# A change to a kernel

A Trainium2 kernel in Tile. Each change is traced through the code before it is run; then its result is given, and at the end why.

## The inputs

From the reference program:

~~~python
kernel_name = 'mk_seq_preln_d1_jaxref_r8_549cf1'
_drawn_inputs = setup_inputs
def setup_inputs(seed: int=0):
    np.random.seed(seed)
    _w = jnp.asarray
    def _L0_attn_setup():
        import jax, jax.numpy as jnp
        import numpy as np
        EPS = 1e-05
        HEADS = 16
        DIM_HEAD = 64
        SCALE = DIM_HEAD ** (-0.5)
        def _layernorm(x, g, b):
            mu = jnp.mean(x, axis=-1, keepdims=True)
            var = jnp.var(x, axis=-1, keepdims=True)
            return (x - mu) * jax.lax.rsqrt(var + EPS) * g + b
        key = jax.random.key(seed)
        ks = jax.random.split(key, 4)
        b, n, dim = (2, 256, 128)
        inner = HEADS * DIM_HEAD
        x = jax.random.normal(ks[0], (b, n, dim), dtype=jnp.float32)
        Wq = jax.random.normal(ks[1], (dim, inner), dtype=jnp.float32) * dim ** (-0.5)
        Wkv = jax.random.normal(ks[2], (dim, 2 * DIM_HEAD), dtype=jnp.float32) * dim ** (-0.5)
        Wo = jax.random.normal(ks[3], (inner, dim), dtype=jnp.float32) * inner ** (-0.5)
        return {'x': x, 'ln1_g': jnp.ones((dim,), jnp.float32), 'ln1_b': jnp.zeros((dim,), jnp.float32), 'Wq': Wq, 'Wkv': Wkv, 'Wo': Wo, 'ln2_g': jnp.ones((dim,), jnp.float32), 'ln2_b': jnp.zeros((dim,), jnp.float32)}
    _L0_attn_in = _L0_attn_setup()
    def _L0_ffn_setup():
        import jax, jax.numpy as jnp
        import numpy as np
        H = 128
        F = 512
        E = 8
        TOP_K = 2
        B, S = (1, 256)
        key = jax.random.key(seed)
        k0, k1, k2, k3 = jax.random.split(key, 4)
        hidden_states = jax.random.normal(k0, (B, S, H), dtype=jnp.float32)
        gate_w = jax.random.normal(k1, (E, H), dtype=jnp.float32) * 0.02
        gate_up_w = jax.random.normal(k2, (E, 2 * F, H), dtype=jnp.float32) * 0.02
        down_w = jax.random.normal(k3, (E, H, F), dtype=jnp.float32) * 0.02
        return {'hidden_states': hidden_states, 'gate_w': gate_w, 'gate_up_w': gate_up_w, 'down_w': down_w}
    _L0_ffn_in = _L0_ffn_setup()
    _d = {'L0_attn_x': _L0_attn_in['x'], 'L0_attn_ln1_g': _L0_attn_in['ln1_g'], 'L0_attn_ln1_b': _L0_attn_in['ln1_b'], 'L0_attn_Wq': _L0_attn_in['Wq'], 'L0_attn_Wkv': _L0_attn_in['Wkv'], 'L0_attn_Wo': _L0_attn_in['Wo'], 'L0_attn_ln2_g': _L0_attn_in['ln2_g'], 'L0_attn_ln2_b': _L0_attn_in['ln2_b'], 'L0_ffn_gate_w': _L0_ffn_in['gate_w'], 'L0_ffn_gate_up_w': _L0_ffn_in['gate_up_w'], 'L0_ffn_down_w': _L0_ffn_in['down_w']}
    _x0 = _d['L0_attn_x']
    _d['L0_attn_x'] = jax.random.normal(jax.random.fold_in(jax.random.key(seed), 1), (4, 512, 128), dtype=_x0.dtype)
    del _x0
    return _d
def setup_inputs(seed=0):
    import zlib
    import numpy as np
    out = dict(_drawn_inputs(seed))
    spreads = {'L0_attn_ln1_g': (1.0, 0.2),
     'L0_attn_ln1_b': (0.0, 0.1),
     'L0_attn_ln2_g': (1.0, 0.2),
     'L0_attn_ln2_b': (0.0, 0.1)}
    factors = {'L0_ffn_gate_w': 8.0, 'L0_ffn_gate_up_w': 8.0, 'L0_ffn_down_w': 8.0}
    for name, (base, spread) in spreads.items():
        noise = np.random.default_rng([zlib.crc32(name.encode()), seed]).standard_normal(out[name].shape)
        drawn = base * np.exp(spread * noise) if base else spread * noise
        out[name] = jnp.asarray(drawn.astype(out[name].dtype))
    for name, factor in factors.items():
        out[name] = (out[name] * factor).astype(out[name].dtype)
    return out
~~~

## The kernel

This version passes the check below.

~~~python
from contextlib import ExitStack
import concourse.bass as bass
import concourse.tile as tile
from concourse import mybir
from concourse.masks import make_identity
from concourse._compat import with_exitstack
F32 = mybir.dt.float32
AF = mybir.ActivationFunctionType
ALU = mybir.AluOpType
AX = mybir.AxisListType
EPS = 1e-05
HEADS = 16
DH = 64
SCALE = DH ** (-0.5)
@with_exitstack
def tile_attention_then_moe(
    ctx: ExitStack,
    tc: tile.TileContext,
    x: bass.AP,
    g1: bass.AP,
    b1: bass.AP,
    wq: bass.AP,
    wkv: bass.AP,
    wo: bass.AP,
    g2: bass.AP,
    b2: bass.AP,
    gate_t: bass.AP,
    gu_t: bass.AP,
    down_t: bass.AP,
    out: bass.AP,
):
    nc = tc.nc
    P = 128
    B, S, D = x.shape
    NT = S // P
    NP = HEADS // 2
    E, F2 = gu_t.shape[1:]
    F = F2 // 2
    NF = F // P
    const = ctx.enter_context(tc.tile_pool(name="const", bufs=1))
    p2 = ctx.enter_context(tc.tile_pool(name="p2", bufs=2))
    p1 = ctx.enter_context(tc.tile_pool(name="p1", bufs=1))
    p4 = ctx.enter_context(tc.tile_pool(name="p4", bufs=4))
    p3 = ctx.enter_context(tc.tile_pool(name="p3", bufs=3))
    small = ctx.enter_context(tc.tile_pool(name="small", bufs=4))
    ps_sc = ctx.enter_context(tc.tile_pool(name="ps_sc", bufs=2, space=bass.MemoryType.PSUM))
    ps_tp = ctx.enter_context(tc.tile_pool(name="ps_tp", bufs=3, space=bass.MemoryType.PSUM))
    ps_av = ctx.enter_context(tc.tile_pool(name="ps_av", bufs=1, space=bass.MemoryType.PSUM))
    xs = []
    for b in range(B):
        xb = const.tile([P, NT, D], F32, tag=f"x{b}", name=f"x{b}")
        nc.sync.dma_start(xb, x[b].rearrange("(c p) d -> p c d", p=P))
        xs.append(xb)
    g1_sb = const.tile([P, 1], F32, tag="g1", name="g1_sb")
    b1_sb = const.tile([P, 1], F32, tag="b1", name="b1_sb")
    nc.scalar.dma_start(g1_sb, g1.rearrange("(p o) -> p o", o=1))
    nc.scalar.dma_start(b1_sb, b1.rearrange("(p o) -> p o", o=1))
    wkk = const.tile([P, 2, DH], F32, tag="wkk", name="wkk")
    wv = const.tile([P, DH], F32, tag="wv", name="wv")
    for j in range(2):
        nc.scalar.dma_start(wkk[:, j, :], wkv[:, 0:DH])
    nc.scalar.dma_start(wv, wkv[:, DH : 2 * DH])
    wq_sb = const.tile([P, NP, P], F32, tag="wq", name="wq_sb")
    nc.scalar.dma_start(wq_sb, wq.rearrange("d (c i) -> d c i", i=P))
    wo_sb = const.tile([P, NP, D], F32, tag="wo", name="wo_sb")
    nc.sync.dma_start(wo_sb, wo.rearrange("(c p) d -> p c d", p=P))
    g2_sb = const.tile([P, D], F32, tag="g2", name="g2_sb")
    b2_sb = const.tile([P, D], F32, tag="b2", name="b2_sb")
    nc.sync.dma_start(g2_sb, g2.partition_broadcast(P))
    nc.sync.dma_start(b2_sb, b2.partition_broadcast(P))
    gate_sb = const.tile([P, E], F32, tag="gate", name="gate_sb")
    nc.sync.dma_start(gate_sb, gate_t)
    gu_sb, down_sb = [], []
    for e in range(E):
        w = const.tile([P, F2], F32, tag=f"gu{e}", name=f"gu{e}")
        nc.sync.dma_start(w, gu_t[:, e, :])
        gu_sb.append(w)
        w = const.tile([P, NF, D], F32, tag=f"down{e}", name=f"down{e}")
        nc.sync.dma_start(w, down_t[:, e])
        down_sb.append(w)
    ident = const.tile([P, P], F32, tag="ident", name="ident")
    make_identity(nc, ident)
    neg_half = const.tile([P, NT], F32, tag="neg_half", name="neg_half")
    nc.gpsimd.memset(neg_half, -0.5)
    rank = const.tile([P, NT, E], F32, tag="rank", name="rank")
    for e in range(E):
        nc.gpsimd.memset(rank[:, :, e : e + 1], float(E - e))
    def normalize(dst, src, tag):
        st = small.tile([P, NT, 6], F32, tag="st", name=f"st_{tag}")
        mv = small.tile([P, NT, 2], F32, tag="mv", name=f"mv_{tag}")
        for c in range(NT):
            nc.vector.bn_stats(st[:, c, :], src[:, c, :])
        for c in range(NT):
            nc.vector.bn_aggr(mv[:, c, :], st[:, c, :])
        ve = small.tile([P, NT], F32, tag="ve", name=f"ve_{tag}")
        nc.vector.tensor_scalar_add(ve, mv[:, :, 1], EPS)
        rstd = small.tile([P, NT], F32, tag="rstd", name=f"rstd_{tag}")
        nc.gpsimd.tensor_tensor(rstd, ve, neg_half, ALU.pow)
        for c in range(NT):
            nc.vector.tensor_scalar(
                dst[:, c, :], src[:, c, :], mv[:, c, 0:1], rstd[:, c : c + 1],
                ALU.subtract, ALU.mult,
            )
    def project(b):
        y = p2.tile([P, NT, D], F32, tag="ln", name=f"y_{b}")
        normalize(y, xs[b], f"a{b}")
        xn = p2.tile([P, NT, D], F32, tag="ln", name=f"xn_{b}")
        normalize(xn, y, f"b{b}")
        tp = ps_tp.tile([P, NT, P], F32, tag="tp", name=f"tp_x_{b}")
        for c in range(NT):
            nc.tensor.transpose(tp[:, c, :], xn[:, c, :], ident)
        xnT = p2.tile([P, NT, P], F32, tag="xnT", name=f"xnT_{b}")
        nc.vector.tensor_scalar(xnT, tp, g1_sb, b1_sb, ALU.mult, ALU.add)
        xnT_flat = xnT.rearrange("p c t -> p (c t)")
        kp = ps_tp.tile([P, S], F32, tag="tp", name=f"kp_{b}")
        nc.tensor.matmul(kp, wkk.rearrange("p j d -> p (j d)"), xnT_flat, start=True, stop=True)
        kT = p2.tile([P, S], F32, tag="kT", name=f"kT_{b}")
        nc.scalar.copy(kT, kp)
        vp = ps_tp.tile([P, NT, DH], F32, tag="tp", name=f"vp_{b}")
        for c in range(NT):
            nc.tensor.matmul(vp[:, c, :], xnT[:, c, :], wv, start=True, stop=True)
        v = p2.tile([P, NT, DH], F32, tag="v", name=f"v_{b}")
        nc.vector.tensor_copy(v, vp)
        qT = p2.tile([P, NP, S], F32, tag="qT", name=f"qT_{b}")
        for c in range(0, NP, 2):
            qp = ps_sc.tile([P, 2, S], F32, tag="sc", name=f"qp_{b}_{c}")
            for j in range(2):
                nc.tensor.matmul(qp[:, j, :], wq_sb[:, c + j, :], xnT_flat, start=True, stop=True)
            if c % 4 == 0:
                nc.scalar.mul(qT[:, c : c + 2, :], qp, SCALE)
            else:
                nc.vector.tensor_scalar_mul(qT[:, c : c + 2, :], qp, SCALE)
        return qT, kT, v
    def attend(b, p, qT, kT, v, oT):
        exT = p2.tile([P, 2, NT, S], F32, tag="exT", name=f"exT_{b}_{p}")
        for t in range(NT):
            sc = ps_sc.tile([P, 2, S], F32, tag="sc", name=f"sc_{b}_{p}_{t}")
            for j in range(2):
                half = slice(j * DH, (j + 1) * DH)
                nc.tensor.matmul(
                    sc[:, j, :], qT[half, p, t * P : (t + 1) * P], kT[half, :],
                    start=True, stop=True,
                )
            nmax = small.tile([P, 2], F32, tag="nmax", name=f"nmax_{b}_{p}_{t}")
            nc.vector.tensor_reduce(nmax, sc, AX.X, ALU.max, negate=True)
            ex = p4.tile([P, 2, S], F32, tag="ex", name=f"ex_{b}_{p}_{t}")
            den = small.tile([P, 2], F32, tag="den", name=f"den_{b}_{p}_{t}")
            for j in range(2):
                nc.scalar.activation(
                    ex[:, j, :], sc[:, j, :], AF.Exp, bias=nmax[:, j : j + 1],
                    accum_out=den[:, j : j + 1],
                )
            rden = small.tile([P, 2], F32, tag="rden", name=f"rden_{b}_{p}_{t}")
            nc.vector.reciprocal(rden, den)
            for j in range(2):
                nc.gpsimd.tensor_scalar_mul(ex[:, j, :], ex[:, j, :], rden[:, j : j + 1])
            for j in range(2):
                tp = ps_tp.tile([P, NT, P], F32, tag="tp", name=f"tp_{b}_{p}_{t}_{j}")
                for c in range(NT):
                    nc.tensor.transpose(tp[:, c, :], ex[:, j, c * P : (c + 1) * P], ident)
                at = exT[:, j, :, t * P : (t + 1) * P]
                if j == 0 and t % 2 == 0:
                    nc.scalar.copy(at, tp)
                else:
                    nc.vector.tensor_copy(at, tp)
        av = ps_av.tile([P, S], F32, tag="av", name=f"av_{b}_{p}")
        for c in range(NT):
            for j in range(2):
                nc.tensor.matmul(
                    av[j * DH : (j + 1) * DH, :], v[:, c, :], exT[:, j, c, :],
                    start=(c == 0), stop=(c == NT - 1),
                )
        nc.scalar.copy(oT[:, p, :], av)
    def output(b, oT, y):
        for t in range(NT):
            yp = ps_tp.tile([P, D], F32, tag="tp", name=f"yp_{b}_{t}")
            for c in range(NP):
                last = nc.tensor.matmul(
                    yp, oT[:, c, t * P : (t + 1) * P], wo_sb[:, c, :],
                    start=(c == 0), stop=(c == NP - 1),
                )
            nc.scalar.copy(y[:, t, :], yp)
        return last
    def between(b, y):
        yn = p2.tile([P, NT, D], F32, tag="ln", name=f"yn_{b}")
        normalize(yn, y, f"c{b}")
        nc.gpsimd.tensor_tensor(yn, yn, g2_sb.unsqueeze(1).to_broadcast([P, NT, D]), ALU.mult)
        nc.gpsimd.tensor_tensor(yn, yn, b2_sb.unsqueeze(1).to_broadcast([P, NT, D]), ALU.add)
        nc.gpsimd.tensor_tensor(xs[b], xs[b], yn, ALU.add)
        hn = p2.tile([P, NT, D], F32, tag="ln", name=f"hn_{b}")
        normalize(hn, xs[b], f"d{b}")
        tp = ps_tp.tile([P, NT, P], F32, tag="tp", name=f"tp_h_{b}")
        for c in range(NT):
            nc.tensor.transpose(tp[:, c, :], hn[:, c, :], ident)
        hT = const.tile([P, NT, P], F32, tag=f"hT{b}", name=f"hT_{b}")
        nc.vector.tensor_copy(hT, tp)
        return hT
    def route(b, hT):
        def t1(what):
            return small.tile([P, NT], F32, tag=what, name=f"{what}_{b}")
        def t8(what):
            return small.tile([P, NT, E], F32, tag=what, name=f"{what}_{b}")
        def wide(a):
            return a.unsqueeze(2).to_broadcast([P, NT, E])
        def first_largest(a, what):
            m, eq, r, hit = t1("m_" + what), t8("eq_" + what), t1("r_" + what), t8("hit_" + what)
            nc.vector.tensor_reduce(m, a, AX.X, ALU.max)
            nc.vector.tensor_tensor(eq, a, wide(m), ALU.is_equal)
            nc.vector.tensor_tensor(eq, eq, rank, ALU.mult)
            nc.vector.tensor_reduce(r, eq, AX.X, ALU.max)
            nc.vector.tensor_tensor(hit, eq, wide(r), ALU.is_equal)
            return hit
        lp = ps_tp.tile([P, NT, E], F32, tag="tp", name=f"lp_{b}")
        for c in range(NT):
            nc.tensor.matmul(lp[:, c, :], hT[:, c, :], gate_sb, start=True, stop=True)
        lmax, lg, pr, ssum, rsum = t1("lmax"), t8("lg"), t8("pr"), t1("ssum"), t1("rsum")
        nc.vector.tensor_reduce(lmax, lp, AX.X, ALU.max)
        nc.vector.tensor_tensor(lg, lp, wide(lmax), ALU.subtract)
        nc.scalar.activation(pr, lg, AF.Exp)
        nc.vector.tensor_reduce(ssum, pr, AX.X, ALU.add)
        nc.vector.reciprocal(rsum, ssum)
        nc.vector.tensor_tensor(pr, pr, wide(rsum), ALU.mult)
        hit1 = first_largest(pr, "a")
        rest = t8("rest")
        nc.vector.scalar_tensor_tensor(rest, hit1, -2.0, pr, ALU.mult, ALU.add)
        hit2 = first_largest(rest, "b")
        top, tsum, trec = t8("top"), t1("tsum"), t1("trec")
        nc.vector.tensor_tensor(top, hit1, hit2, ALU.add)
        nc.vector.tensor_tensor(top, top, pr, ALU.mult)
        nc.vector.tensor_reduce(tsum, top, AX.X, ALU.add)
        nc.vector.reciprocal(trec, tsum)
        comb = const.tile([P, NT, E], F32, tag=f"comb{b}", name=f"comb_{b}")
        nc.vector.tensor_tensor(comb, top, wide(trec), ALU.mult)
        return comb
    def experts(b, hT, comb):
        hT_flat = hT.rearrange("p c t -> p (c t)")
        for e in range(E):
            act = p2.tile([P, NF, S], F32, tag="exT", name=f"act_{b}_{e}")
            for f in range(NF):
                gu = ps_sc.tile([P, 2, S], F32, tag="sc", name=f"gu_{b}_{e}_{f}")
                for j in range(2):
                    at = j * F + f * P
                    nc.tensor.matmul(
                        gu[:, j, :], gu_sb[e][:, at : at + P], hT_flat, start=True, stop=True
                    )
                ge = p3.tile([P, S], F32, tag="ge", name=f"ge_{b}_{e}_{f}")
                nc.scalar.activation(ge, gu[:, 0, :], AF.Gelu)
                nc.vector.tensor_tensor(act[:, f, :], ge, gu[:, 1, :], ALU.mult)
            dn = ps_tp.tile([P, NT, D], F32, tag="tp", name=f"dn_{b}_{e}")
            for c in range(NT):
                for f in range(NF):
                    nc.tensor.matmul(
                        dn[:, c, :], act[:, f, c * P : (c + 1) * P], down_sb[e][:, f, :],
                        start=(f == 0), stop=(f == NF - 1),
                    )
            for c in range(NT):
                nc.vector.scalar_tensor_tensor(
                    xs[b][:, c, :], dn[:, c, :], comb[:, c, e : e + 1], xs[b][:, c, :],
                    ALU.mult, ALU.add,
                )
        nc.sync.dma_start(out[b].rearrange("(c p) d -> p c d", p=P), xs[b])
    hTs, combs, last = [], [], None
    qkv = project(0)
    for b in range(B):
        y = p2.tile([P, NT, D], F32, tag="y", name=f"y_at_{b}")
        oT = p1.tile([P, NP, S], F32, tag="oT", name=f"oT_{b}")
        for p in range(NP):
            attend(b, p, *qkv, oT)
            if p == NP // 2 and b + 1 < B:
                ahead = project(b + 1)
        last = output(b, oT, y)
        if b + 1 < B:
            qkv = ahead
        hTs.append(between(b, y))
        combs.append(route(b, hTs[b]))
    with tc.issue_after(last.ins):
        for b in range(B):
            experts(b, hTs[b], combs[b])
_OUT = ((4, 512, 128), "float32")
def kernel(**inputs):
    import numpy as _np
    import concourse.bacc as _bacc
    import concourse.tile as _tile
    from concourse import mybir as _mybir
    from concourse.bass_utils import run_bass_kernel_spmd as _run
    def given(name):
        return _np.asarray(inputs["L0_" + name])
    gate_up, down = given("ffn_gate_up_w"), given("ffn_down_w")
    E, D, F = down.shape
    laid = {
        "x": given("attn_x"),
        "ln1_g": given("attn_ln1_g"),
        "ln1_b": given("attn_ln1_b"),
        "wq": given("attn_Wq"),
        "wkv": given("attn_Wkv"),
        "wo": given("attn_Wo"),
        "ln2_g": given("attn_ln2_g"),
        "ln2_b": given("attn_ln2_b"),
        "gate_t": given("ffn_gate_w").T,
        "gate_up_t": gate_up.transpose(2, 0, 1),
        "down_t": down.transpose(0, 2, 1).reshape(E, F // 128, 128, D).transpose(2, 0, 1, 3),
    }
    nc = _bacc.Bacc("TRN2", target_bir_lowering=False, num_devices=1)
    arrays, args = {}, []
    for name, a in laid.items():
        a = _np.ascontiguousarray(a)
        arrays[f"in_{name}_dram"] = a
        args.append(nc.dram_tensor(f"in_{name}_dram", a.shape, _mybir.dt.from_np(a.dtype), kind="ExternalInput").ap())
    args.append(nc.dram_tensor("out_0_dram", _OUT[0], _mybir.dt.from_np(_np.dtype(_OUT[1])), kind="ExternalOutput").ap())
    with _tile.TileContext(nc) as tc:
        tile_attention_then_moe(tc, *args)
    r = _run(nc, [arrays], core_ids=[0])
    return r.results[0]["out_0_dram"]
~~~

## The check

Each version is built for the chip and then run in the instruction-level simulator with its race detector on. The run must end, and the outputs must be finite and agree with the reference within bounds. A version can fail by a data race, a semaphore race, a deadlock, NaN or inf, wrong values, a read of memory that it has not written, or a refusal by the build. The simulator fills memory that was never written with NaN and refuses most reads of bytes that still belong to an earlier tile. Tile gives a tile its slot at its first write; tiles of one tag take their slots in the order in which the code first writes them, while other ready work may be reordered; a deadlock over slots is found when the kernel is built.

## Change 1, to the kernel above

~~~diff
--- before.py
+++ after.py
@@ -12,6 +12,7 @@
 HEADS = 16
 DH = 64
 SCALE = DH ** (-0.5)
+TURN = 3
 @with_exitstack
 def tile_attention_then_moe(
     ctx: ExitStack,
@@ -40,7 +41,7 @@
     const = ctx.enter_context(tc.tile_pool(name="const", bufs=1))
     p2 = ctx.enter_context(tc.tile_pool(name="p2", bufs=2))
     p1 = ctx.enter_context(tc.tile_pool(name="p1", bufs=1))
-    p4 = ctx.enter_context(tc.tile_pool(name="p4", bufs=4))
+    p5 = ctx.enter_context(tc.tile_pool(name="p5", bufs=5))
     p3 = ctx.enter_context(tc.tile_pool(name="p3", bufs=3))
     small = ctx.enter_context(tc.tile_pool(name="small", bufs=4))
     ps_sc = ctx.enter_context(tc.tile_pool(name="ps_sc", bufs=2, space=bass.MemoryType.PSUM))
@@ -104,65 +105,76 @@
     def project(b):
         y = p2.tile([P, NT, D], F32, tag="ln", name=f"y_{b}")
         normalize(y, xs[b], f"a{b}")
+        yield
         xn = p2.tile([P, NT, D], F32, tag="ln", name=f"xn_{b}")
         normalize(xn, y, f"b{b}")
+        yield
         tp = ps_tp.tile([P, NT, P], F32, tag="tp", name=f"tp_x_{b}")
         for c in range(NT):
             nc.tensor.transpose(tp[:, c, :], xn[:, c, :], ident)
         xnT = p2.tile([P, NT, P], F32, tag="xnT", name=f"xnT_{b}")
         nc.vector.tensor_scalar(xnT, tp, g1_sb, b1_sb, ALU.mult, ALU.add)
         xnT_flat = xnT.rearrange("p c t -> p (c t)")
+        yield
         kp = ps_tp.tile([P, S], F32, tag="tp", name=f"kp_{b}")
         nc.tensor.matmul(kp, wkk.rearrange("p j d -> p (j d)"), xnT_flat, start=True, stop=True)
         kT = p2.tile([P, S], F32, tag="kT", name=f"kT_{b}")
         nc.scalar.copy(kT, kp)
+        yield
         vp = ps_tp.tile([P, NT, DH], F32, tag="tp", name=f"vp_{b}")
         for c in range(NT):
             nc.tensor.matmul(vp[:, c, :], xnT[:, c, :], wv, start=True, stop=True)
         v = p2.tile([P, NT, DH], F32, tag="v", name=f"v_{b}")
         nc.vector.tensor_copy(v, vp)
+        yield
         qT = p2.tile([P, NP, S], F32, tag="qT", name=f"qT_{b}")
-        for c in range(0, NP, 2):
-            qp = ps_sc.tile([P, 2, S], F32, tag="sc", name=f"qp_{b}_{c}")
-            for j in range(2):
-                nc.tensor.matmul(qp[:, j, :], wq_sb[:, c + j, :], xnT_flat, start=True, stop=True)
-            if c % 4 == 0:
-                nc.scalar.mul(qT[:, c : c + 2, :], qp, SCALE)
+        for c in range(NP):
+            qp = ps_tp.tile([P, S], F32, tag="tp", name=f"qp_{b}_{c}")
+            nc.tensor.matmul(qp, wq_sb[:, c, :], xnT_flat, start=True, stop=True)
+            if c % 2 == 0:
+                nc.scalar.mul(qT[:, c, :], qp, SCALE)
             else:
-                nc.vector.tensor_scalar_mul(qT[:, c : c + 2, :], qp, SCALE)
-        return qT, kT, v
-    def attend(b, p, qT, kT, v, oT):
-        exT = p2.tile([P, 2, NT, S], F32, tag="exT", name=f"exT_{b}_{p}")
-        for t in range(NT):
-            sc = ps_sc.tile([P, 2, S], F32, tag="sc", name=f"sc_{b}_{p}_{t}")
-            for j in range(2):
-                half = slice(j * DH, (j + 1) * DH)
-                nc.tensor.matmul(
-                    sc[:, j, :], qT[half, p, t * P : (t + 1) * P], kT[half, :],
-                    start=True, stop=True,
-                )
-            nmax = small.tile([P, 2], F32, tag="nmax", name=f"nmax_{b}_{p}_{t}")
-            nc.vector.tensor_reduce(nmax, sc, AX.X, ALU.max, negate=True)
-            ex = p4.tile([P, 2, S], F32, tag="ex", name=f"ex_{b}_{p}_{t}")
-            den = small.tile([P, 2], F32, tag="den", name=f"den_{b}_{p}_{t}")
-            for j in range(2):
-                nc.scalar.activation(
-                    ex[:, j, :], sc[:, j, :], AF.Exp, bias=nmax[:, j : j + 1],
-                    accum_out=den[:, j : j + 1],
-                )
-            rden = small.tile([P, 2], F32, tag="rden", name=f"rden_{b}_{p}_{t}")
-            nc.vector.reciprocal(rden, den)
-            for j in range(2):
-                nc.gpsimd.tensor_scalar_mul(ex[:, j, :], ex[:, j, :], rden[:, j : j + 1])
-            for j in range(2):
-                tp = ps_tp.tile([P, NT, P], F32, tag="tp", name=f"tp_{b}_{p}_{t}_{j}")
-                for c in range(NT):
-                    nc.tensor.transpose(tp[:, c, :], ex[:, j, c * P : (c + 1) * P], ident)
-                at = exT[:, j, :, t * P : (t + 1) * P]
-                if j == 0 and t % 2 == 0:
-                    nc.scalar.copy(at, tp)
-                else:
-                    nc.vector.tensor_copy(at, tp)
+                nc.vector.tensor_scalar_mul(qT[:, c, :], qp, SCALE)
+            if c == NP - 1:
+                qkv[b] = qT, kT, v
+            yield
+    def scores(b, p, t):
+        qT, kT, _ = qkv[b]
+        sc = ps_sc.tile([P, 2, S], F32, tag="sc", name=f"sc_{b}_{p}_{t}")
+        for j in range(2):
+            half = slice(j * DH, (j + 1) * DH)
+            nc.tensor.matmul(
+                sc[:, j, :], qT[half, p, t * P : (t + 1) * P], kT[half, :], start=True, stop=True
+            )
+        return sc
+    def weigh(b, p, t, sc):
+        nmax = small.tile([P, 2], F32, tag="nmax", bufs=6, name=f"nmax_{b}_{p}_{t}")
+        nc.vector.tensor_reduce(nmax, sc, AX.X, ALU.max, negate=True)
+        ex = p5.tile([P, 2, S], F32, tag="ex", name=f"ex_{b}_{p}_{t}")
+        den = small.tile([P, 2], F32, tag="den", bufs=6, name=f"den_{b}_{p}_{t}")
+        for j in range(2):
+            nc.scalar.activation(
+                ex[:, j, :], sc[:, j, :], AF.Exp, bias=nmax[:, j : j + 1],
+                accum_out=den[:, j : j + 1],
+            )
+        return ex, den
+    def divide(b, p, t, ex, den):
+        rden = small.tile([P, 2], F32, tag="rden", bufs=6, name=f"rden_{b}_{p}_{t}")
+        nc.vector.reciprocal(rden, den)
+        for j in range(2):
+            nc.gpsimd.tensor_scalar_mul(ex[:, j, :], ex[:, j, :], rden[:, j : j + 1])
+    def turn(b, p, t, ex, exT):
+        for j in range(2):
+            tp = ps_tp.tile([P, NT, P], F32, tag="tp", name=f"tp_{b}_{p}_{t}_{j}")
+            for c in range(NT):
+                nc.tensor.transpose(tp[:, c, :], ex[:, j, c * P : (c + 1) * P], ident)
+            at = exT[:, j, :, t * P : (t + 1) * P]
+            if j == 0:
+                nc.scalar.copy(at, tp)
+            else:
+                nc.vector.tensor_copy(at, tp)
+    def values(b, p, exT, oT):
+        v = qkv[b][2]
         av = ps_av.tile([P, S], F32, tag="av", name=f"av_{b}_{p}")
         for c in range(NT):
             for j in range(2):
@@ -170,17 +182,60 @@
                     av[j * DH : (j + 1) * DH, :], v[:, c, :], exT[:, j, c, :],
                     start=(c == 0), stop=(c == NT - 1),
                 )
-        nc.scalar.copy(oT[:, p, :], av)
-    def output(b, oT, y):
+            if c == NT - 1:
+                nc.scalar.copy(oT[:, p, :], av)
+            yield
+    def output(b, oT):
+        y = p2.tile([P, NT, D], F32, tag="y", name=f"y_at_{b}")
         for t in range(NT):
             yp = ps_tp.tile([P, D], F32, tag="tp", name=f"yp_{b}_{t}")
             for c in range(NP):
-                last = nc.tensor.matmul(
+                last[0] = nc.tensor.matmul(
                     yp, oT[:, c, t * P : (t + 1) * P], wo_sb[:, c, :],
                     start=(c == 0), stop=(c == NP - 1),
                 )
             nc.scalar.copy(y[:, t, :], yp)
-        return last
+            yield
+        hTs.append(between(b, y))
+        yield
+        combs.append(route(b, hTs[b]))
+        yield
+    def attention():
+        steps = [(b, p, t) for b in range(B) for p in range(NP) for t in range(NT)]
+        per = NP * NT
+        held, exTs, oTs, rows, others = {}, {}, {}, [], []
+        for _ in project(0):
+            pass
+        for i in range(len(steps) + TURN + NT + 1):
+            if i < len(steps):
+                held[i] = [scores(*steps[i])]
+            if 0 <= i - TURN < len(steps):
+                b, p, t = steps[i - TURN]
+                if t == 0:
+                    exTs[b, p] = p2.tile([P, 2, NT, S], F32, tag="exT", name=f"exT_{b}_{p}")
+                turn(b, p, t, held.pop(i - TURN)[0], exTs[b, p])
+            if rows:
+                if next(rows[0], 0) == 0:
+                    rows.pop(0)
+            if 0 <= i - TURN < len(steps) and t == NT - 1:
+                if p == 0:
+                    oTs[b] = p1.tile([P, NP, S], F32, tag="oT", name=f"oT_{b}")
+                rows.append(values(b, p, exTs.pop((b, p)), oTs[b]))
+            if 0 <= i - 1 < len(steps):
+                divide(*steps[i - 1], *held[i - 1])
+            if i < len(steps):
+                held[i] = weigh(*steps[i], *held[i])
+            done = i - TURN - NT
+            if done >= 0 and done % per == per - 1:
+                others.insert(0, output(done // per, oTs[done // per]))
+            if i < len(steps) and i % per == per // 2 - 2 and i // per + 1 < B:
+                others.append(project(i // per + 1))
+            if others:
+                if next(others[0], 0) == 0:
+                    others.pop(0)
+        for piece in others:
+            for _ in piece:
+                pass
     def between(b, y):
         yn = p2.tile([P, NT, D], F32, tag="ln", name=f"yn_{b}")
         normalize(yn, y, f"c{b}")
@@ -259,21 +314,10 @@
                     ALU.mult, ALU.add,
                 )
         nc.sync.dma_start(out[b].rearrange("(c p) d -> p c d", p=P), xs[b])
-    hTs, combs, last = [], [], None
-    qkv = project(0)
-    for b in range(B):
-        y = p2.tile([P, NT, D], F32, tag="y", name=f"y_at_{b}")
-        oT = p1.tile([P, NP, S], F32, tag="oT", name=f"oT_{b}")
-        for p in range(NP):
-            attend(b, p, *qkv, oT)
-            if p == NP // 2 and b + 1 < B:
-                ahead = project(b + 1)
-        last = output(b, oT, y)
-        if b + 1 < B:
-            qkv = ahead
-        hTs.append(between(b, y))
-        combs.append(route(b, hTs[b]))
-    with tc.issue_after(last.ins):
+    hTs, combs, qkv, last = [], [], {}, [None]
+    with tc.manual_schedule():
+        attention()
+    with tc.issue_after(last[0].ins):
         for b in range(B):
             experts(b, hTs[b], combs[b])
 _OUT = ((4, 512, 128), "float32")
~~~

### Trace

1. The diff, hunk by hunk.
- `TURN = 3` is a new constant, the lag from `scores` to `turn`.
- `p4` (4 slots) becomes `p5` (5 slots) for tag `ex`.
- `project` becomes a generator; `qp` moves from the two-bank tag `sc` to the one-bank tag `tp`; the result goes to `qkv[b]`.
- `attend` is split into `scores`, `weigh`, `divide`, `turn` and `values`. `nmax`, `den`, `rden` get 6 slots. The `j == 0` copies all go to the scalar engine.
- `values` and `output` are generators. `output` also calls `between` and `route`.
- `attention()` interleaves everything by step `i`, using lists `rows` and `others`. It runs under `tc.manual_schedule()`.
- The tail uses `last[0].ins`; `experts` is unchanged.

2. SBUF, in bytes per partition.
- `const`: x 8192, g1/b1 64, wkk and wv 768, wq and wo 8192, g2/b2 1024, gate 32, gu 32768, down 16384, ident 512, neg_half and rank 160, hT 8192, comb 512. Sum 76800.
- `p2`: ln 4096, xnT 4096, kT 4096, v 2048, qT 32768, exT 32768, y 4096. Sum 83968.
- `oT` 16384, `ex` 5 × 4096 = 20480, `ge` 6144.
- `small`: 768 + 576 + 1152 + 4096 = 6592.
- Total 210368. The Trainium skill's SBUF page gives about 208 KiB usable, so about 2,500 bytes remain.
PSUM: 2×2 + 3 + 1 = 8 banks, exactly all of them.

3. Is `sc` (2 slots) safe in code order? At step i, `scores(i)` takes the slot of `sc_{i-2}`, whose last readers are the two Exp activations of `weigh(i-2)`, two steps earlier in the code. This closes. `ex_i` is written at step i and last read by `turn` at step i+3, before `weigh(i+3)`; three or four are live and 5 slots hold them. `nmax`, `den`, `rden` live at most two steps.

4. Does `project` finish in time? `per = 32`, so it is appended at i = 14, 46, 78 and advances in the same step. It yields 13 times: i = 14 to 26. `qkv[b] = qT, kT, v` is set before the last yield, at i = 26, and `scores(1,0,0)` reads it at i = 32. `qT_2` is first written at i = 51 and `qT_0` was last read at i = 31. This closes. `output(0)` is inserted at i = 38 (`done = 31`), takes four t pieces, `between`, `route`, and ends by 44, so the `ln` tiles of `project(2)` at 46 do not interleave with those of `between`.

5. Is the new `qp` legal? `[P, S]` is 512 fp32, one 2 KiB bank. It is read by the scalar engine for even c and the vector engine for odd c; both may read PSUM. The Pool engine touches only `ex` in SBUF. This closes.

6. How many steps does one `values` row take? The generator is
`for c in range(NT): ... if c == NT - 1: nc.scalar.copy(...)` then `yield`.
It yields four times, and only a fifth `next` ends it. The driver is
`if next(rows[0], 0) == 0: rows.pop(0)`.
A yield returns None, and `None == 0` is false, so the row stays after its c = 3 piece. The fifth call returns 0 and pops, with no work done for the following row in that step. So a row occupies five steps, while a new row is appended every four.

7. By hand, first trips. Row 0 (p = 0) is appended at i = 6, where `i - TURN = 3`, t = 3, after the `rows` block. c = 0 to 3 run at i = 7, 8, 9, 10. Row 1 is appended at i = 10. At i = 11 row 0 is exhausted and popped. Row 1 runs at 12, 13, 14, 15, and is popped at 16. Row 2 runs at 17 to 20. In general row p runs c = 3 at i = 10 + 5p.

8. Does `exT` (2 slots) survive the drift? `exT_{p+2}` is first written in `turn` at i = 4(p+2) + 3 = 4p + 11.
- p = 0: `exT_2` written at 11, `exT_0` last read at 10. Fine.
- p = 1: `exT_3` written at i = 15. `exT_1` is last read by row 1's c = 3 at i = 15, but `turn` stands before the `rows` block. The first write needs a slot whose last reader stands later in the code.
- p = 2: `exT_4` written at i = 19, `exT_2` last read at i = 20. The gap grows by one per pair.

9. Is that really a cycle, or can the tensor engine run ahead? At i = 15 alone, the transposes need only two of three `tp` slots, and the c = 3 matmul comes next on the same engine, so with each engine holding only its own order this one could resolve. Follow p = 2. At i = 19 both copies out of `tp`, scalar (`j == 0`) and vector (`j == 1`), wait for the slot of `exT_2`, so two `tp` slots stay held. At i = 20 `turn` takes the third `tp` slot for j = 0. For j = 1 it needs a slot held by a stuck copy. Row 2's c = 3 matmul, the last reader of `exT_2`, is after those transposes on the tensor engine.
So: copies wait for the c = 3 matmul, the matmul stands behind the transposes, the transposes wait for the copies. A cycle, provided the written order is held.

10. Is the order held? The diff puts `attention()` inside `with tc.manual_schedule():`, whose body is not printed. Its name and the hand-made interleaving point to the written order being the issue order. Were ordinary reordering still allowed, the matmul at i = 20 has its inputs ready and could go ahead, and this cycle might be escaped.

11. What would then remain? `output(0)` first runs at i = 38 and reads `oT[:, c, ...]` for c = 0 to 7. Row 6's copy stands at i = 40 and row 7's at i = 45. Those two parts of `oT_0` are read, in code order, before anything writes them; tracked dependencies follow code order, so no reordering repairs that. The run would meet NaN or unwritten memory.

12. The end of the loop: `range(128 + 3 + 4 + 1)` ends at i = 135. Row 25 would finish at 135, rows 26 to 31 would not. The last loop drains `others` but not `rows`. These rows are never issued, which again leaves parts of `oT_3` unwritten.

13. `ps_av` with one slot: row p+1 begins only after row p's copy is issued, so its order closes. `last[0]` is set by the final `output(3)` pieces, before `issue_after`.

14. Weighing. The root is the five-step row against a four-step supply. The `exT` slot cycle at i = 15 in a single issue order, or at the latest i = 20 with per-engine order, is met while the kernel is built, before any simulated read. The reads of unwritten `oT` come only if the build gets through. A slot deadlock is expected, with an unwritten read as the alternative.

Verdict before the run: it deadlocks (chance of passing: 2 in 100).

### Result

The version deadlocked.

~~~text
DeadlockException: Deadlock detected!
Tile exT_0_4_764 (needed by I-770, InstTensorCopy from kernel.py::173) is waiting for a slot of tag 'exT' of pool 'p2' (bufs=2); all of that tag's slots are held by exT_0_2_491, exT_0_3_618.
Tile tp_0_4_1_0_796 (needed by I-797, InstMatmult from kernel.py::170) is waiting for a slot of tag 'tp' of pool 'ps_tp' (bufs=3); all of that tag's slots are held by qp_1_0_790, tp_0_4_0_0_765, tp_0_4_0_1_771.
If the tiles on a line above must be live at the same time, raise bufs= for their tag or give some of them another tag.
  line 354, in kernel: with _tile.TileContext(nc) as tc:
~~~

## Trying a fix

Steps 6 to 9 found it: row 2's last read of exT_0_2 comes at i = 20, after exT_0_4 is needed at i = 19. One detail differs: qp_1_0, not tp_0_4_1_0, takes the third tp slot. Each values row must end within its fourth call.

~~~diff
--- before.py
+++ after.py
@@ -185,5 +185,6 @@
             if c == NT - 1:
                 nc.scalar.copy(oT[:, p, :], av)
-            yield
+            else:
+                yield
     def output(b, oT):
         y = p2.tile([P, NT, D], F32, tag="y", name=f"y_at_{b}")
~~~

The fourth call now copies and pops, so pair p reads last at i = 4p + 10, before exT of pair p + 2 at 4p + 11. Row 7 copies at 38, just before output(0) starts; oT_0 is last read at 41 and oT_1 first written at 42. Row 31 ends at 134, within the loop. No tile is added. A remaining risk is the unprinted body of manual_schedule. Chance of passing: 90 in 100.

The patched version passed the check.

The run confirms that the build finishes and the simulated check passes; the patched version was not run on a chip. The patch cures the fault for the check and keeps the interleaving and the lags, giving up only the empty fifth call. "Each values row must end within its fourth call" is too strong: the driver could instead pop an exhausted row and start the next in the same step.

## Why change 1 failed

The deciding rule, from the message and the code, is that a tag's slot frees only after the last use of the tile that holds it, here its last reader, which must be reachable in the order held. Before the change, `attend` wrote all of a pair's `values` matmuls and the copy to `oT` before the next pair's first copy into `exT`, so with two slots the last reader always stood ahead of the reuse. In the change, row 2's c = 3 matmul stands behind transposes that wait for a `tp` slot. Two of the three slots wait for copies into `exT_0_4`, and the third holds `qp_1_0`, whose `nc.scalar.mul` stands behind one of those copies.

On a chip. The build stops while the instructions are being ordered, so no program exists and nothing reaches a chip.

The trace in hindsight. The forecast was right. Steps 6 to 9 decided it.
Step 9 is false in "At i = 20 `turn` takes the third `tp` slot for j = 0": `qp_1_0` took that slot at i = 19, and the j = 0 tile is the one that waits.
Step 10 rested on the unprinted body of `manual_schedule`; the result settles that the matmul did not run ahead. Of step 14's two places, i = 15 was passed, since `exT_0_3` already holds a slot.
Step 5's "The Pool engine touches only `ex` in SBUF" is too narrow: `normalize` also computes `rstd` on that engine, and `between` runs three `nc.gpsimd.tensor_tensor` calls on `yn` and `xs[b]`. All of these operands are in SBUF, so the conclusion of step 5 stands.
The second fault of steps 11 and 12 (`oT` read early, rows 26 to 31 never issued) was not run. The patched version lacks it: row 7 ends at i = 38, ahead of `output(0)` in that step, and row 31 at 134.

To carry over. When hand-interleaved generators feed rotating tiles, count the driver's calls per generator, including the call that only finds it exhausted, against the rate at which new ones are appended. Then compare each slot's last read with the step that reuses it. A last read that comes later in the code, as at i = 15, deadlocks only if it stands behind work that itself waits for that reuse.
